# Expert output phase reworked to four PSUM banks and four input slots, its last eight token tiles interleaved with the first attention maxima, and the first feature and value loads moved to the SP queue

A Trainium2 kernel in raw Bass, reviewed for correctness before it was run.

## The reference

~~~python
import numpy as np
import jax
import jax.numpy as jnp
def _softmax(x, axis=-1):
    return jax.nn.softmax(x, axis=axis)
def _gelu(x):
    return jax.nn.gelu(x, approximate=True)
def _silu(x):
    return jax.nn.silu(x)
def _sigmoid(x):
    return jax.nn.sigmoid(x)
def _layernorm(x, axis=-1, eps=1e-05):
    m = jnp.mean(x, axis=axis, keepdims=True)
    v = jnp.var(x, axis=axis, keepdims=True)
    return (x - m) / jnp.sqrt(v + eps)
def _scatter_add(tgt, idx, src, axis=0):
    return tgt.at[idx].add(src)
def _segment_sum(src, seg, n):
    return jax.ops.segment_sum(src, seg, n)
kernel_name = 'mk_prb_d1_jaxref_r4_e87aea'
def setup_inputs(seed: int=0):
    np.random.seed(seed)
    _w = jnp.asarray
    def _L0_attn_setup():
        import jax, jax.numpy as jnp
        import numpy as np
        B, S, D = (2, 512, 256)
        H = 16
        DK = 256
        DV = 256
        EPS = 1e-05
        key = jax.random.key(seed)
        k1, k2, k3, k4 = jax.random.split(key, 4)
        x = jax.random.normal(k1, (B, S, D), dtype=jnp.float32)
        Wq = jax.random.normal(k2, (DK, D), dtype=jnp.float32) * 0.02
        Wk = jax.random.normal(k3, (DK, D), dtype=jnp.float32) * 0.02
        Wv = jax.random.normal(k4, (DV, D), dtype=jnp.float32) * 0.02
        return {'x': x, 'Wq': Wq, 'Wk': Wk, 'Wv': Wv}
    _L0_attn_in = _L0_attn_setup()
    def _L0_ffn_setup():
        import jax, jax.numpy as jnp
        import numpy as np
        D_MODEL = 256
        HIDDEN = 1024
        NUM_EXPERTS = 8
        TOP_K = 2
        key = jax.random.key(seed)
        k_x, k_g, k_in, k_out = jax.random.split(key, 4)
        bound_in = 1.0 / HIDDEN
        bound_out = 1.0 / D_MODEL
        x = jax.random.normal(k_x, (2, 512, D_MODEL), dtype=jnp.float32)
        w_gate = jax.random.uniform(k_g, (NUM_EXPERTS, D_MODEL), dtype=jnp.float32, minval=-D_MODEL ** (-0.5), maxval=D_MODEL ** (-0.5))
        w_in = jax.random.uniform(k_in, (NUM_EXPERTS, HIDDEN, D_MODEL), dtype=jnp.float32, minval=-bound_in, maxval=bound_in)
        w_out = jax.random.uniform(k_out, (NUM_EXPERTS, D_MODEL, HIDDEN), dtype=jnp.float32, minval=-bound_out, maxval=bound_out)
        return {'x': x, 'w_gate': w_gate, 'w_in': w_in, 'w_out': w_out}
    _L0_ffn_in = _L0_ffn_setup()
    _d = {'L0_attn_x': _L0_attn_in['x'], 'L0_attn_Wq': _L0_attn_in['Wq'], 'L0_attn_Wk': _L0_attn_in['Wk'], 'L0_attn_Wv': _L0_attn_in['Wv'], 'L0_ffn_w_gate': _L0_ffn_in['w_gate'], 'L0_ffn_w_in': _L0_ffn_in['w_in'], 'L0_ffn_w_out': _L0_ffn_in['w_out']}
    _x0 = _d['L0_attn_x']
    _d['L0_attn_x'] = jax.random.normal(jax.random.fold_in(jax.random.key(seed), 1), (4, 1024, 256), dtype=_x0.dtype)
    del _x0
    return _d
def reference(L0_attn_x, L0_attn_Wq, L0_attn_Wk, L0_attn_Wv, L0_ffn_w_gate, L0_ffn_w_in, L0_ffn_w_out):
    def _L0_attn_ref(x, Wq, Wk, Wv):
        import jax, jax.numpy as jnp
        import numpy as np
        B, S, D = (2, 512, 256)
        H = 16
        DK = 256
        DV = 256
        EPS = 1e-05
        b, s, d = x.shape
        dkh = DK // H
        dvh = DV // H
        Q = (x @ Wq.T).reshape(H, b, s, dkh)
        K = (x @ Wk.T).reshape(H, b, s, dkh)
        V = (x @ Wv.T).reshape(H, b, s, dvh)
        scores = jnp.einsum('hbqd,hbkd->hbqk', Q, K)
        atten = jax.nn.softmax(scores, axis=-1)
        out = jnp.einsum('hbqk,hbkd->hbqd', atten, V).reshape(b, s, -1)
        y = out + x
        mu = jnp.mean(y, axis=(1, 2), keepdims=True)
        var = jnp.var(y, axis=(1, 2), keepdims=True)
        return (y - mu) / jnp.sqrt(var + EPS)
    def _L0_ffn_ref(x, w_gate, w_in, w_out):
        import jax, jax.numpy as jnp
        import numpy as np
        D_MODEL = 256
        HIDDEN = 1024
        NUM_EXPERTS = 8
        TOP_K = 2
        B, S, D = x.shape
        E = w_in.shape[0]
        xt = x.reshape(-1, D)
        logits = (xt @ w_gate.T).astype(jnp.float32)
        top_logits, top_idx = jax.lax.top_k(logits, TOP_K)
        top_gates = jax.nn.softmax(top_logits, axis=-1).astype(x.dtype)
        gates = (jax.nn.one_hot(top_idx, E, dtype=x.dtype) * top_gates[..., None]).sum(axis=1)
        y = jnp.zeros_like(xt)
        for e in range(E):
            h = xt @ w_in[e].T
            y = y + gates[:, e:e + 1] * (h @ w_out[e].T)
        return y.reshape(B, S, D)
    x = L0_attn_x
    xn = _layernorm(x, axis=-1)
    x = x + _L0_attn_ref(xn, L0_attn_Wq, L0_attn_Wk, L0_attn_Wv) + _L0_ffn_ref(xn, L0_ffn_w_gate, L0_ffn_w_in, L0_ffn_w_out)
    return x
_drawn_inputs = setup_inputs
def setup_inputs(seed=0):
    import zlib
    import numpy as np
    out = dict(_drawn_inputs(seed))
    spreads = {}
    factors = {'L0_attn_Wq': 8.0,
     'L0_attn_Wk': 8.0,
     'L0_attn_Wv': 8.0,
     'L0_ffn_w_gate': 22.411,
     'L0_ffn_w_in': 8.0,
     'L0_ffn_w_out': 8.0}
    for name, (base, spread) in spreads.items():
        noise = np.random.default_rng([zlib.crc32(name.encode()), seed]).standard_normal(out[name].shape)
        drawn = base * np.exp(spread * noise) if base else spread * noise
        out[name] = jnp.asarray(drawn.astype(out[name].dtype))
    for name, factor in factors.items():
        out[name] = (out[name] * factor).astype(out[name].dtype)
    return out
~~~

## The kernel before

This version passed the check below.

Parts that the change does not touch are left out, as marked.

~~~python
import concourse.bass as bass
from concourse import mybir
from contextlib import ExitStack
FP32 = mybir.dt.float32
FP32R = mybir.dt.float32r
BF16 = mybir.dt.bfloat16
ALU = mybir.AluOpType
ACT = mybir.ActivationFunctionType
AX = mybir.AxisListType
P = 128
EPS = 1e-5
BIG = 3e38
def attention_and_experts(nc, x, wq_t, wk_t, wv_t, wg_t, w_in, w_out_t, out):
    BATCH, S, D = x.shape
    T = BATCH * S
    NT = T // P
    KT = D // P
    HEADS = 16
    DH = D // HEADS
    NB = HEADS * BATCH
    TB = T // NB
    G = D // DH
    POS = TB * G
    NKT = POS // P
    HALF = POS // 2
    TC = 4
    CH = TC * P
    NC = T // CH
    BC = CH // TB
    E, HID, _ = w_in.shape
    HU = HID // 2 // P
    VW = DH + 1
    TERMS_Q = (0, 1, 2, 0, 1, 0)
    TERMS_K = (0, 0, 0, 1, 1, 2)
    FR = DH * len(TERMS_Q)
    SR = FR + 3
    SLOTS = 4
    TPB = NT // BATCH
    x_v = x.rearrange("a (t p) d -> p (a t) d", p=P)
    out_v = out.rearrange("a (t p) d -> p (a t) d", p=P)
    qk_d = nc.dram_tensor("qk_d", [2, KT * P, T], FP32, kind="Internal").ap()
    third_d = nc.dram_tensor("third_d", [2, 3, NB * DH, POS], BF16, kind="Internal").ap()
    xth_d = nc.dram_tensor("xth_d", [KT, P, T], FP32, kind="Internal").ap()
    xtl_d = nc.dram_tensor("xtl_d", [KT, P, T], FP32, kind="Internal").ap()
    v_d = nc.dram_tensor("v_d", [T, 2, NKT * VW], FP32, kind="Internal").ap()
    max_d = nc.dram_tensor("max_d", [2, P, 32], BF16, kind="Internal").ap()
    ctx = ExitStack()
    with ctx:
        def sb(name, shape, dt=FP32):
            return ctx.enter_context(nc.sbuf_tensor(name, shape, dt))
        def sem(name, n=None):
            if n is None:
                return ctx.enter_context(nc.semaphore(name))
            return [ctx.enter_context(nc.semaphore(f"{name}{i}")) for i in range(n)]
# ... lines 55 to 84 left out
        oh1 = sb("oh1", [P, NT, E])
        oh2 = sb("oh2", [P, NT, E])
        lm = sb("lm", [P, NT, E])
        gates = sb("gates", [P, NT, E])
        top1 = sb("top1", [P, NT])
        top2 = sb("top2", [P, NT])
        first = sb("first", [P, NT])
        gap = sb("gap", [P, NT])
        ex = sb("ex", [P, NT])
        gs = sb("gs", [P, NT])
        g1 = sb("g1", [P, NT])
        g2 = sb("g2", [P, NT])
        xtth = sb("xtth", [P, 2, KT, P], FP32R)
        xttl = sb("xttl", [P, 2, KT, P], FP32R)
        wp = sb("wp", [P, 4, POS])
        win = [wp[:, 2 * s, :].rearrange("p (h d) -> p h d", h=HU) for s in range(2)]
        wout = [wp[:, 2 * s + 1, :].rearrange("p (h d) -> p h d", h=HU) for s in range(2)]
        dq = [[stage[:, 2 * f:2 * f + 2, :].rearrange("p k t -> p (k t)") for f in range(2)],
              [xnc[:, f].rearrange("p t d -> p (t d)") for f in range(2)]]
        room = [wp[:, i, :] for i in range(4)] + [spare[:, i].rearrange("p t d -> p (t d)") for i in range(2)]
        room = [r.bitcast(BF16)[:, h * POS:(h + 1) * POS] for r in room for h in range(2)]
        third = [[room[6 * p + 3 * f:6 * p + 3 * f + 3] for f in range(2)] for p in range(2)]
        qf = sb("qf", [SR, SLOTS, POS], BF16)
        kf = sb("kf", [SR, SLOTS, POS], BF16)
        vb = sb("vb", [P, 2, NKT, VW])
        negm = sb("negm", [P, 2, NKT])
# ... lines 111 to 118 left out
        dev2 = sb("dev2", [P, BATCH])
        bmean = sb("bmean", [P, BATCH, 2])
        bvar = sb("bvar", [P, BATCH])
        brstd = sb("brstd", [P, BATCH])
        bshift = sb("bshift", [P, BATCH])
        ps = ctx.enter_context(nc.psum_tensor("ps", [P, 8, 512], FP32))
        XT_BANK = (0, 1)
        QK_BANK = (2, 3, 2, 3)
        V_BANK = (5, 6)
        M_BANK = (4, 7)
        MAX_BANK = (0, 2)
        ST_BANK = (4, 5)
        PV_BANK = 6
        TR_BANK = 7
        w_small = sem("w_small")
        x_in = sem("x_in", 2)
        const_step = sem("const_step")
        stats_done = sem("stats_done")
        part_done = sem("part_done")
        mv_done = sem("mv_done")
        veps_done = sem("veps_done")
        rstd_done = sem("rstd_done")
        xn_done = sem("xn_done")
        xn_saved = sem("xn_saved", 2)
        xt_psum = sem("xt_psum", 2)
# ... lines 144 to 159 left out
        gates_done = sem("gates_done")
        dq_in = sem("dq_in", 4)
        hi_done = sem("hi_done", 2)
        r1_done = sem("r1_done", 2)
        mid_done = sem("mid_done", 2)
        lo_done = sem("lo_done", 2)
        third_out = sem("third_out", 4)
        w_in_s = sem("w_in_s", 2)
        first_half = sem("first_half")
        m_ready = sem("m_ready")
        mh_done = sem("mh_done")
        ml_done = sem("ml_done")
        xtt_in = sem("xtt_in", 2)
        y_ready = sem("y_ready", 2)
        ff_step = sem("ff_step", 2)
        att_const = sem("att_const")
        feat_in = sem("feat_in", SLOTS)
        vb_in = sem("vb_in", 2)
        st_ready = sem("st_ready", 2)
        exp_done = sem("exp_done", 2)
        pv_done = sem("pv_done", 4)
        pv_evac = sem("pv_evac")
        max_ready = sem("max_ready", 2)
        max_done = sem("max_done", 2)
        msplit = sem("msplit")
        mt_done = sem("mt_done")
        mrow_out = sem("mrow_out", 2)
# ... lines 187 to 197 left out
        o_out = sem("o_out", 2)
        def feature_loads(n):
            block_rows = bass.ds(n * DH, DH)
            for first_row, terms in ((0, 3), (3, 2), (5, 1)):
                rows = slice(first_row * DH, (first_row + terms) * DH)
                yield qf, rows, third_d[0, 0:terms, block_rows, :]
                yield kf, rows, third_d[1, first_row // 2 if terms < 3 else 0, block_rows, :
                                        ].unsqueeze(0).to_broadcast([terms, DH, POS])
        def value_loads(n, par):
            for o in range(2):
                yield (vb[o * TB:(o + 1) * TB, par].rearrange("p k v -> p (k v)"),
# ... lines 209 to 211 left out
        def _(sp):
            def load_x(c, k, p):
                sp.wait_ge(x_in[p], 16 * k)
                sp.dma_start(acc[:, bass.ds(TC * c, TC), :], x_v[:, bass.ds(TC * c, TC), :]).then_inc(x_in[p], 16)
            def load_weights(e):
                for s in range(2):
                    if s == 0:
                        sp.wait_ge(first_half, e)
                    else:
                        sp.wait_ge(ml_done, KT * e)
                    rows = bass.ds(e * HID + s * HU * P, HU * P)
                    sp.dma_start(win[s], w_in.rearrange("e h d -> (e h) d")[rows, :]
                                 .rearrange("(p h) d -> p h d", h=HU)).then_inc(w_in_s[s], 16)
                    sp.dma_start(wout[s], w_out_t.rearrange("e h d -> (e h) d")[rows, :]
                                 .rearrange("(p h) d -> p h d", h=HU)).then_inc(w_in_s[s], 16)
            load_x(0, 0, 0)
            load_weights(0)
            load_x(1, 0, 1)
            with sp.Fori(1, NC // 2) as k:
                load_x(2 * k, k, 0)
                load_weights(2 * k - 1)
                load_x(2 * k + 1, k, 1)
                load_weights(2 * k)
            load_weights(E - 1)
            for p in range(2):
                sp.wait_ge(xt_stored[p], 32 * NC // 2)
            with sp.Fori(0, NT // 2) as k:
                for p in range(2):
                    sp.wait_ge(y_ready[p], 4 * k)
                    for half, src in ((xtth, xth_d), (xttl, xtl_d)):
                        sp.dma_start(half[:, p].bitcast(FP32), src[:, :, bass.ds((2 * k + p) * P, P)]
                                     .rearrange("k p t -> p k t")).then_inc(xtt_in[p], 16)
            def features(n, slot):
                for dst, rows, source in feature_loads(n):
                    sp.dma_start(dst[rows, slot, :], source).then_inc(feat_in[slot], 16)
            def values(n, par):
                for dst, source in value_loads(n, par):
                    sp.dma_start(dst, source).then_inc(vb_in[par], 16)
            def max_rows(slot, par, nth, gen_in, gen_slot):
                sp.wait_ge(mt_done, nth + 1)
                sp.wait_ge(mrow_in[(slot + 2) % SLOTS], 16 * gen_in)
                sp.dma_start(max_d[par], mt32[:, par]).then_inc(mrow_out[par], 16)
                sp.wait_ge(mrow_out[par], 16 * (gen_slot + 1))
                for c in range(3):
                    sp.dma_start(qf[FR + c:FR + c + 1, slot, :].rearrange("o (t q r) -> o t q r", q=4, r=32),
                                 max_d[par].rearrange("(q c t) r -> c t q r", q=4, c=4)[c:c + 1]
                                 ).then_inc(mrow_in[slot], 16)
            max_rows(0, 0, 0, 0, 0)
            def step(i, u):
                n = SLOTS * i + u
                sp.wait_ge(pv_done[3], 2 * n)
                values(n + 1, (u + 1) % 2)
                m = u + 1
                max_rows(m % SLOTS, m % 2, n + 1, 3 * (i if u == 0 else i + (m - 2) // SLOTS + 1),
                         2 * i + m // 2)
            def step_features(i, u):
                for h in range(2):
                    sp.wait_ge(st_ready[h], NKT * (SLOTS * i + u + 1))
                features(SLOTS * i + u + SLOTS, u)
            with sp.Fori(0, NB // SLOTS - 1) as i:
                for u in range(SLOTS):
# ... lines 273 to 276 left out
            with sp.Fori(0, NC // 2) as k:
                for p in range(2):
                    sp.wait_ge(o_done, 2 * k + p + 1)
                    sp.dma_start(out_v[:, bass.ds(TC * (2 * k + p), TC), :],
                                 spare[:, p]).then_inc(o_out[p], 16)
            for p in range(2):
                sp.wait_ge(o_out[p], 16 * NC // 2)
        @block.gpsimd
        def _(pool):
            nc.gpsimd.memset(ident[:], 0.0).then_inc(const_step, 1)
            nc.gpsimd.memset(onesm[:], 1.0 / P).then_inc(const_step, 1)
            for value, tile in ((-0.5, mhalf), (EPS, epst), (0.0, zero)):
                nc.gpsimd.memset(tile[:], value).then_inc(const_step, 1)
            for e in range(E):
                nc.gpsimd.memset(rank[:, e:e + 1], float(E - e)).then_inc(const_step, 1)
            pool.wait_ge(const_step, 5 + E)
            nc.gpsimd.affine_select(out=ident[:], in_=ident[:], compare_op=ALU.not_equal, fill=1.0,
                                    base=0, pattern=[[-1, P]], channel_multiplier=1).then_inc(const_step, 1)
            with pool.Fori(0, NC // 2) as k:
                for p in range(2):
                    c = 2 * k + p
                    pool.wait_ge(mv_done, 2 * (c + 1))
                    nc.gpsimd.tensor_tensor(veps[:], var[:], epst[:, 0:TC], ALU.add).then_inc(veps_done, 1)
                    pool.wait_ge(veps_done, c + 1)
                    nc.gpsimd.tensor_tensor(rstd[:], veps[:], mhalf[:, 0:TC], ALU.pow).then_inc(rstd_done, 1)
                    pool.wait_ge(xn_done, TC * (c + 1))
                    nc.gpsimd.tensor_tensor(xn[:, bass.ds(TC * c, TC), :], xnc[:, p],
                                            zero[:, 0:TC].unsqueeze(2).to_broadcast([P, TC, D]),
                                            ALU.add).then_inc(xn_saved[p], 1)
            with pool.Fori(0, NC // 2) as k:
                for p in range(2):
# ... lines 308 to 314 left out
            def max_thirds(nth, par, gen):
# ... lines 316 to 318 left out
                c0, c1, c2 = (mpart[:, par, 8 * c:8 * c + 8] for c in range(3))
                nc.gpsimd.tensor_tensor(c0, negm[:, par], zero[:], ALU.add).then_inc(msplit, 1)
                pool.wait_ge(msplit, 4 * nth + 1)
                nc.gpsimd.tensor_tensor(mrest[:, par], negm[:, par], c0, ALU.subtract).then_inc(msplit, 1)
# ... lines 323 to 349 left out
        def _(act):
# ... lines 351 to 390 left out
            def v_store(c):
# ... lines 392 to 394 left out
                act.dma_start(v_d[bass.ds(c * CH, CH)].rearrange("(t p) o f -> p t (o f)", p=P),
                              vstage[:].rearrange("p t o k v -> p t (o k v)")).then_inc(v_stored, 16)
            def chunk(c, following=None):
                qk_out(c)
# ... lines 399 to 416 left out
            def load_qk(c, p, gen):
                for f in range(2):
                    act.wait_ge(third_out[2 * p + f], 48 * gen)
                    for b in range(BC):
                        act.dma_start(dq[p][f][b * DH:(b + 1) * DH].rearrange("d (g t) -> d g t", t=TB),
                                      qk_d[f].rearrange("(g d) t -> d g t", d=DH)
                                      [:, :, bass.ds(c * CH + b * TB, TB)]).then_inc(dq_in[2 * p + f], 16)
            def split_qk(c, p, gen):
                for f in range(2):
# ... lines 426 to 430 left out
                for f in range(2):
                    act.wait_ge(mid_done[f], c + 1)
                    act.wait_ge(lo_done[f], c + 1)
                    for r in range(3):
                        act.dma_start(third_d[f, r, bass.ds(c * P, P), :], third[p][f][r]
                                      ).then_inc(third_out[2 * p + f], 16)
            act.wait_ge(stage_out, 16 * NC)
            for p in range(2):
                act.wait_ge(xn_saved[p], NC // 2)
            act.wait_ge(ml_done, KT * E)
            load_qk(0, 0, 0)
            act.wait_ge(gap_done, 1)
            nc.scalar.activation(ex[:], gap[:], ACT.Exp).then_inc(gexp_done, 1)
            with act.Fori(0, NC // 2 - 1) as k:
                load_qk(2 * k + 1, 1, k)
                split_qk(2 * k, 0, k)
                load_qk(2 * k + 2, 0, k + 1)
                split_qk(2 * k + 1, 1, k)
            load_qk(NC - 1, 1, NC // 2 - 1)
            split_qk(NC - 2, 0, NC // 2 - 1)
            split_qk(NC - 1, 1, NC // 2 - 1)
            for s in third_out:
                act.wait_ge(s, 48 * NC // 2)
            act.wait_ge(v_stored, 16 * NC)
            for dst, source in value_loads(0, 0):
                act.dma_start(dst, source).then_inc(vb_in[0], 16)
            for n in range(SLOTS):
                for dst, rows, source in feature_loads(n):
                    act.dma_start(dst[rows, n, :], source).then_inc(feat_in[n], 16)
            def exps(n, kt):
                for h in range(2):
                    act.wait_ge(pv_done[kt % 4], 2 * n + kt // 4)
                    act.wait_ge(st_ready[h], NKT * n + kt + 1)
                    nc.scalar.activation(wp[:, kt % 4, h * HALF:(h + 1) * HALF], ps[:, ST_BANK[h], :],
                                         ACT.Exp).then_inc(exp_done[h], 1)
            def pv_out_at(i, u):
                n = SLOTS * i + u
                act.wait_ge(pv_done[3], 2 * n + 2)
                act.wait_ge(tr_done, 2 * i + u // 2)
                nc.scalar.copy(ot[:, :, u % 2, :], ps[:, PV_BANK, 0:4 * TB].rearrange("p (g t) -> p g t", t=TB)
                               ).then_inc(pv_evac, 1)
# ... lines 472 to 491 left out
        def _(dve):
            nc.vector.memset(vstage[:, :, :, :, DH:VW], 1.0).then_inc(ones_done, 1)
            def layernorm(c, k, p):
                dve.wait_ge(x_in[p], 16 * (k + 1))
                for t in range(TC):
                    nc.vector.bn_stats(st[:, t, :], acc[:, bass.ds(TC * c + t, 1), :].rearrange("p o d -> p (o d)")
                                       ).then_inc(stats_done, 1)
                dve.wait_ge(stats_done, TC * (c + 1))
                nc.vector.tensor_tensor(part[:, 0], st[:, :, 1], st[:, :, 4], ALU.add).then_inc(part_done, 1)
                nc.vector.tensor_tensor(part[:, 1], st[:, :, 1], st[:, :, 4], ALU.subtract).then_inc(part_done, 1)
                nc.vector.tensor_tensor(part[:, 2], st[:, :, 2], st[:, :, 5], ALU.add).then_inc(part_done, 1)
                dve.wait_ge(part_done, 4 * c + 3)
                nc.vector.tensor_scalar(mean[:], part[:, 0], 0.5, None, ALU.mult).then_inc(mv_done, 1)
                nc.vector.scalar_tensor_tensor(out=part[:, 3], in0=part[:, 1], scalar=0.25, in1=part[:, 1],
                                               op0=ALU.mult, op1=ALU.mult).then_inc(part_done, 1)
                dve.wait_ge(part_done, 4 * c + 4)
                nc.vector.scalar_tensor_tensor(out=var[:], in0=part[:, 2], scalar=1.0 / D, in1=part[:, 3],
                                               op0=ALU.mult, op1=ALU.add).then_inc(mv_done, 1)
                dve.wait_ge(rstd_done, c + 1)
                dve.wait_ge(xt_psum[p], KT * k)
                dve.wait_ge(xn_saved[p], k)
                for t in range(TC):
                    nc.vector.tensor_scalar(xnc[:, p, t, :], acc[:, bass.ds(TC * c + t, 1), :].rearrange("p o d -> p (o d)"),
                                            mean[:, t:t + 1], rstd[:, t:t + 1], ALU.subtract, ALU.mult).then_inc(xn_done, 1)
                dve.wait_ge(xn_done, TC * (c + 1))
            def lo_halves(c, k, p, first=False):
                if not first:
                    dve.wait_ge(v_ready[1], 2 * (c - 1))
# ... lines 520 to 542 left out
            m_lo(0)
            nc.vector.memset(kf[FR:SR, :, :], 1.0).then_inc(att_const, 1)
            nc.vector.memset(mpart[:], 0.0).then_inc(att_const, 1)
            with dve.Fori(0, NC // 2 - 1) as k:
                for p in range(2):
                    chunk(2 * k + p, (k + p, 1 - p), (k + 1, p))
            chunk(NC - 2, (NC // 2 - 1, 1))
            steps = [0]
            def g(instruction):
                instruction.then_inc(gate_step, 1)
                steps[0] += 1
                dve.wait_ge(gate_step, steps[0])
            def wide(a):
                return a[:].unsqueeze(2).to_broadcast([P, NT, E])
            for h in range(2):
                dve.wait_ge(lg_evac[h], 2 * NC)
            dve.wait_ge(const_step, 6 + E)
            def pick(logits, top, onehot):
                g(nc.vector.reduce_max(top[:], logits[:], AX.X))
                g(nc.vector.tensor_tensor(eq[:], logits[:], wide(top), ALU.is_equal))
                g(nc.vector.tensor_tensor(eq[:], eq[:], rank[:].unsqueeze(1).to_broadcast([P, NT, E]), ALU.mult))
                g(nc.vector.reduce_max(first[:], eq[:], AX.X))
                g(nc.vector.tensor_tensor(onehot[:], eq[:], wide(first), ALU.is_equal))
            pick(lg, top1, oh1)
            g(nc.vector.scalar_tensor_tensor(out=lm[:], in0=oh1[:], scalar=-BIG, in1=lg[:], op0=ALU.mult, op1=ALU.add))
            pick(lm, top2, oh2)
            nc.vector.tensor_tensor(gap[:], top2[:], top1[:], ALU.subtract).then_inc(gap_done, 1)
            dve.wait_ge(gexp_done, 1)
            g(nc.vector.tensor_scalar(gs[:], ex[:], 1.0, None, ALU.add))
            g(nc.vector.reciprocal(g1[:], gs[:]))
            g(nc.vector.tensor_tensor(g2[:], ex[:], g1[:], ALU.mult))
            g(nc.vector.tensor_tensor(lm[:], oh1[:], wide(g1), ALU.mult))
            g(nc.vector.tensor_tensor(eq[:], oh2[:], wide(g2), ALU.mult))
            nc.vector.tensor_tensor(gates[:], lm[:], eq[:], ALU.add).then_inc(gates_done, 1)
            dve.wait_ge(gates_done, 1)
            with dve.Fori(0, NT // 2) as k:
                for p in range(2):
                    tile = acc[:, bass.ds(2 * k + p, 1), :].rearrange("p o d -> p (o d)")
                    for e in range(E):
                        if e % 2 == 0:
                            dve.wait_ge(y_ready[p], 4 * k + e // 2 + 1)
                        dve.wait_ge(ff_step[p], E * k + e)
                        nc.vector.scalar_tensor_tensor(
                            out=tile, in0=ps[:, 4 * p + e // 2, (e % 2) * D:(e % 2 + 1) * D],
                            scalar=gates[:, bass.ds(2 * k + p, 1), e:e + 1].rearrange("p o e -> p (o e)"),
                            in1=tile, op0=ALU.mult, op1=ALU.add).then_inc(ff_step[p], 1)
            dve.wait_ge(ff_step[1], E * NT // 2)
            nc.vector.memset(ps[:, PV_BANK, :], 0.0).then_inc(att_const, 1)
            def maxima(nth, slot_gen, par, qt):
                if qt == 0 and slot_gen is not None:
                    dve.wait_ge(msplit, slot_gen)
                dve.wait_ge(max_ready[qt % 2], 4 * nth + qt // 2 + 1)
                b = MAX_BANK[qt % 2]
                nc.vector.tensor_reduce(negm[:, par, qt:qt + 1], ps[:, b:b + 2, :].rearrange("p b c -> p (b c)"),
                                        AX.X, ALU.max, negate=True).then_inc(max_done[qt % 2], 1)
            def max_transpose(nth, par, gen):
                dve.wait_ge(msplit, 4 * (nth + 1))
                dve.wait_ge(mrow_out[par], 16 * gen)
                nc.vector.transpose(mt32[:, par], mpart[:, par]).then_inc(mt_done, 1)
            o = ps[:, TR_BANK, :].rearrange("p (g c v) -> p g c v", g=4, c=4)
# ... lines 603 to 611 left out
            def statistics(pair):
                dve.wait_ge(y_done, pair + 1)
                nc.vector.bn_stats(ystat[:, bass.ds(pair, 1), :].rearrange("p o s -> p (o s)"),
                                   xn[:, bass.ds(pair, 1), :].rearrange("p o d -> p (o d)")).then_inc(ystat_done, 1)
            def step(i, u, pair=None, has_max=True, has_rows=True):
                n = SLOTS * i + u
                for qt in range(NKT):
                    if has_max:
                        maxima(n + 2, 4 * (n + 1), u % 2, qt)
                    if qt == 1 and has_rows:
                        max_transpose(n + 1, (u + 1) % 2, 2 * i + (u + 1) // 2)
                    if pair is not None and u % 2 == 0 and qt == 3:
                        denominators(pair)
                    if pair is not None and u % 2 == 0 and qt == 5:
                        normalise(pair)
                    if pair is not None and u % 2 == 1 and qt == 3:
                        statistics(pair)
            dve.wait_ge(att_const, 3)
            for n in range(2):
                for qt in range(NKT):
                    maxima(n, None, n, qt)
                if n == 0:
                    max_transpose(0, 0, 0)
            for u in range(SLOTS):
                step(0, u, pair=0 if u >= 2 else None)
            with dve.Fori(1, NB // SLOTS - 1) as i:
                for u in range(SLOTS):
                    step(i, u, pair=2 * i + u // 2 - 1)
            last = NB // SLOTS - 1
            for u in range(SLOTS):
                step(last, u, pair=2 * last + u // 2 - 1, has_max=u < 2, has_rows=u < 3)
            denominators(NB // 2 - 1)
            normalise(NB // 2 - 1)
            statistics(NB // 2 - 1)
            dve.wait_ge(ystat_done, NT)
            for b in range(BATCH):
                last_aggr = nc.vector.bn_aggr(bmv[:, b, :], ystat[:, b * TPB:(b + 1) * TPB, :].rearrange("p t s -> p (t s)"))
            last_aggr.then_inc(fin_d, 1)
            dve.wait_ge(fin_pe, 1)
            nc.vector.tensor_copy(bmean[:], ps[:, 0, 0:2 * BATCH].rearrange("p (b s) -> p b s", s=2)).then_inc(fin_d, 1)
            dve.wait_ge(fin_d, 2)
            nc.vector.tensor_tensor(dev2[:], bmv[:, :, 0], bmean[:, :, 0], ALU.subtract).then_inc(fin_d, 1)
            dve.wait_ge(fin_d, 3)
            nc.vector.tensor_tensor(dev2[:], dev2[:], dev2[:], ALU.mult).then_inc(fin_d, 1)
            dve.wait_ge(fin_pe, 2)
            nc.vector.tensor_tensor(bvar[:], bmean[:, :, 1], ps[:, 1, 0:BATCH], ALU.add).then_inc(fin_d, 1)
            dve.wait_ge(fin_d, 5)
            nc.vector.tensor_scalar(bvar[:], bvar[:], EPS, None, ALU.add).then_inc(fin_d, 1)
            dve.wait_ge(fin_pool, 1)
            nc.vector.scalar_tensor_tensor(out=bshift[:], in0=bmean[:, :, 0], scalar=-1.0, in1=brstd[:],
                                           op0=ALU.mult, op1=ALU.mult).then_inc(fin_d, 1)
            with dve.Fori(0, NC // 2) as k:
                for p in range(2):
                    dve.wait_ge(z_done, 2 * k + p + 1)
                    dve.wait_ge(o_out[p], 16 * k)
                    nc.vector.tensor_tensor(spare[:, p], xnc[:, p],
                                            acc[:, bass.ds(TC * (2 * k + p), TC), :], ALU.add).then_inc(o_done, 1)
        @block.tensor
        def _(pe):
            def transposes(c, k, p):
                pe.wait_ge(xn_done, TC * (c + 1))
                pe.wait_ge(xtl_done, KT * c)
                for kt in range(KT):
                    for t in range(TC):
                        last = nc.tensor.transpose(ps[:, XT_BANK[kt], t * P:(t + 1) * P],
                                                   xnc[:, p, t, kt * P:(kt + 1) * P], ident[:])
                    last.then_inc(xt_psum[p], 1)
            def project_qk(c, p):
                pe.wait_ge(xtl_done, KT * (c + 1))
                for o in range(4):
                    pe.wait_ge(qk_evac, 4 * c + o - 1 if o > 1 else 4 * c)
                    products = [(w, v, kt) for w, v in ((wqkh, xth), (wqkh, xtl), (wqkl, xth)) for kt in range(KT)]
                    for i, (w, v, kt) in enumerate(products):
                        last = nc.tensor.matmul(ps[:, QK_BANK[o], :], w[:, o // 2, kt, (o % 2) * P:(o % 2 + 1) * P],
                                                v[:, p, kt, :], start=i == 0, stop=i == len(products) - 1)
                    last.then_inc(qk_ready, 1)
            def project_v(c, p, t):
                bank = V_BANK[t % 2]
                pe.wait_ge(v_evac[t % 2], 2 * c + t // 2)
                pe.wait_ge(lg_evac[t % 2], 2 * c + t // 2)
                products = [(x_t, w, kt) for kt in range(KT) for x_t, w in ((xth, wvgh), (xth, wvgl), (xtl, wvgh))]
                for i, (x_t, w, kt) in enumerate(products):
                    last = nc.tensor.matmul(ps[:, bank, 0:D + E], x_t[:, p, kt, t * P:(t + 1) * P], w[:, kt, :],
                                            start=i == 0, stop=i == len(products) - 1)
                last.then_inc(v_ready[t % 2], 1)
            def expert_product(e, s):
                if s == 0:
                    pe.wait_ge(ml_done, KT * e)
                pe.wait_ge(w_in_s[s], 32 * (e + 1))
                for dh in range(KT):
# ... lines 702 to 705 left out
                    if s == 1:
                        last.then_inc(m_ready, 1)
                    elif dh == KT - 1:
                        last.then_inc(first_half, 1)
            def chunk(c, p, k_next=None):
                project_qk(c, p)
# ... lines 712 to 718 left out
                    expert_product(c + 1, 0)
                    expert_product(c + 1, 1)
            expert_product(0, 0)
            pe.wait_ge(const_step, 6 + E)
            transposes(0, 0, 0)
            expert_product(0, 1)
            pe.wait_ge(w_lo, 2)
            with pe.Fori(0, NC // 2 - 1) as k:
                for p in range(2):
                    chunk(2 * k + p, p, k + p)
            chunk(NC - 2, 0, NC // 2 - 1)
            chunk(NC - 1, 1)
            pe.wait_ge(ml_done, KT * E)
            pe.wait_ge(qk_evac, 4 * NC)
            for h in range(2):
                pe.wait_ge(v_evac[h], 2 * NC)
                pe.wait_ge(lg_evac[h], 2 * NC)
            with pe.Fori(0, NT // 2) as k:
                for p in range(2):
                    pe.wait_ge(xtt_in[p], 32 * (k + 1))
                    pe.wait_ge(ff_step[p], E * k)
                    for j in range(E // 2):
                        products = [(v, m, kt) for kt in range(KT) for v, m in ((xtth, mth), (xtth, mtl), (xttl, mth))]
                        for i, (v, m, kt) in enumerate(products):
                            last = nc.tensor.matmul(ps[:, 4 * p + j, :], v[:, p, kt, :],
                                                    m[:, kt, 2 * j:2 * j + 2, :].rearrange("p e d -> p (e d)"),
                                                    start=i == 0, stop=i == len(products) - 1)
                        last.then_inc(y_ready[p], 1)
            def max_scores(i, u, n, qt):
                if qt == 0:
                    pe.wait_ge(feat_in[u], 96 * (i + 1))
                pe.wait_ge(max_done[qt % 2], 4 * n + qt // 2)
                for h in range(2):
                    last = nc.tensor.matmul(ps[:, MAX_BANK[qt % 2] + h, :], qf[0:FR, u, qt * P:(qt + 1) * P],
                                            kf[0:FR, u, h * HALF:(h + 1) * HALF], start=True, stop=True)
                last.then_inc(max_ready[qt % 2], 1)
            def scores(i, u, n, kt):
                if kt == 0:
                    pe.wait_ge(mrow_in[u], 48 * (i + 1))
                for h in range(2):
                    pe.wait_ge(exp_done[h], NKT * n + kt)
                    nc.tensor.matmul(ps[:, ST_BANK[h], :], kf[0:SR, u, kt * P:(kt + 1) * P],
                                     qf[0:SR, u, h * HALF:(h + 1) * HALF], start=True, stop=True
                                     ).then_inc(st_ready[h], 1)
            def sum_values(n, par, gen, kt):
                if kt == 0:
                    pe.wait_ge(vb_in[par], 32 * (gen + 1))
                    pe.wait_ge(pv_evac, n)
                for h in range(2):
                    pe.wait_ge(exp_done[h], NKT * n + kt + 1)
                for j in range(4):
                    last = nc.tensor.matmul(ps[32 * j:32 * j + VW, PV_BANK, 0:POS // 4], vb[:, par, kt, :],
                                            wp[:, kt % 4, j * (POS // 4):(j + 1) * (POS // 4)],
                                            start=kt == 0, stop=kt == NKT - 1, tile_position=(0, 32 * j))
                last.then_inc(pv_done[kt % 4], 1)
            def to_token_rows(pair):
                pe.wait_ge(pv_evac, 2 * pair + 2)
                pe.wait_ge(norm_done, pair)
                for g in range(4):
                    last = nc.tensor.transpose(ps[:, TR_BANK, g * P:(g + 1) * P],
                                               ot[:, g].rearrange("p b t -> p (b t)"), ident[:])
                last.then_inc(tr_done, 1)
            def step(i, u, pair=None, before=True, has_max=True):
                n = SLOTS * i + u
                for kt in range(0, NKT, 2):
                    scores(i, u, n, kt)
                    if has_max:
                        for t in (kt, kt + 1):
                            max_scores(i + (u + 2) // SLOTS, (u + 2) % SLOTS, n + 2, t)
                    scores(i, u, n, kt + 1)
                    for t in (kt - 2, kt - 1):
                        if kt:
                            sum_values(n, u % 2, 2 * i + u // 2, t)
                        elif before:
                            sum_values(n - 1, (u - 1) % 2, 2 * i + (u - 1) // 2, NKT + t)
                    if kt == 2 and pair is not None:
                        to_token_rows(pair)
            for p in range(2):
                pe.wait_ge(ff_step[p], E * NT // 2)
            pe.wait_ge(att_const, 2)
            for n in range(2):
                for qt in range(NKT):
                    max_scores(0, n, n, qt)
            pe.wait_ge(att_const, 3)
            for u in range(SLOTS):
                step(0, u, pair=0 if u == 2 else None, before=u > 0)
            with pe.Fori(1, NB // SLOTS - 1) as i:
                for u in range(SLOTS):
                    step(i, u, pair=2 * i + u // 2 - 1 if u % 2 == 0 else None)
            last_i = NB // SLOTS - 1
            for u in range(SLOTS):
                step(last_i, u, pair=2 * last_i + u // 2 - 1 if u % 2 == 0 else None, has_max=u < 2)
            for t in (NKT - 2, NKT - 1):
                sum_values(NB - 1, 1, NB // 2 - 1, t)
            to_token_rows(NB // 2 - 1)
# ... lines 814 to 816 left out
            pe.wait_ge(fin_d, 4)
            nc.tensor.matmul(ps[:, 1, 0:BATCH], onesm[:], dev2[:], start=True, stop=True).then_inc(fin_pe, 1)
def build(nc, arrays, out_shape):
    args = [nc.dram_tensor(name, a.shape, mybir.dt.from_np(a.dtype), kind="ExternalInput").ap()
            for name, a in arrays.items()]
    result = nc.dram_tensor("result", out_shape, FP32, kind="ExternalOutput").ap()
# ... lines 823 to 844 left out
~~~

## The change

The change overlaps the tail of the mixture-of-experts phase with the start of attention. Expert outputs now use only PSUM banks 4 to 7, so banks 0 to 3 are free for the row-maximum scores of the first two head blocks, which run between the last eight token tiles. The transposed inputs get four slots instead of two, and top-2 gating starts on the first seven chunks before the last one is evacuated. The first feature and value loads move from the ACT queue to SP, where the feature loads wait for the first chunk of split Q/K to be in DRAM.

~~~diff
--- before.py
+++ after.py
@@ -35,8 +35,10 @@
     FR = DH * len(TERMS_Q)
     SR = FR + 3
     SLOTS = 4
     TPB = NT // BATCH
+    XS = 4
+    Y1 = NT - NKT
     x_v = x.rearrange("a (t p) d -> p (a t) d", p=P)
     out_v = out.rearrange("a (t p) d -> p (a t) d", p=P)
     qk_d = nc.dram_tensor("qk_d", [2, KT * P, T], FP32, kind="Internal").ap()
     third_d = nc.dram_tensor("third_d", [2, 3, NB * DH, POS], BF16, kind="Internal").ap()
@@ -93,10 +95,10 @@
         ex = sb("ex", [P, NT])
         gs = sb("gs", [P, NT])
         g1 = sb("g1", [P, NT])
         g2 = sb("g2", [P, NT])
-        xtth = sb("xtth", [P, 2, KT, P], FP32R)
-        xttl = sb("xttl", [P, 2, KT, P], FP32R)
+        xtth = sb("xtth", [P, XS, KT, P], FP32R)
+        xttl = sb("xttl", [P, XS, KT, P], FP32R)
         wp = sb("wp", [P, 4, POS])
         win = [wp[:, 2 * s, :].rearrange("p (h d) -> p h d", h=HU) for s in range(2)]
         wout = [wp[:, 2 * s + 1, :].rearrange("p (h d) -> p h d", h=HU) for s in range(2)]
         dq = [[stage[:, 2 * f:2 * f + 2, :].rearrange("p k t -> p (k t)") for f in range(2)],
@@ -127,8 +129,9 @@
         V_BANK = (5, 6)
         M_BANK = (4, 7)
         MAX_BANK = (0, 2)
         ST_BANK = (4, 5)
+        Y_BANK = (4, 5, 6, 7)
         PV_BANK = 6
         TR_BANK = 7
         w_small = sem("w_small")
         x_in = sem("x_in", 2)
@@ -168,11 +171,11 @@
         first_half = sem("first_half")
         m_ready = sem("m_ready")
         mh_done = sem("mh_done")
         ml_done = sem("ml_done")
-        xtt_in = sem("xtt_in", 2)
-        y_ready = sem("y_ready", 2)
-        ff_step = sem("ff_step", 2)
+        xtt_in = sem("xtt_in", XS)
+        y_ready = sem("y_ready", E // 2)
+        ff_added = sem("ff_added", E // 2)
         att_const = sem("att_const")
         feat_in = sem("feat_in", SLOTS)
         vb_in = sem("vb_in", 2)
         st_ready = sem("st_ready", 2)
@@ -234,14 +237,20 @@
                 load_weights(2 * k)
             load_weights(E - 1)
             for p in range(2):
                 sp.wait_ge(xt_stored[p], 32 * NC // 2)
-            with sp.Fori(0, NT // 2) as k:
-                for p in range(2):
-                    sp.wait_ge(y_ready[p], 4 * k)
-                    for half, src in ((xtth, xth_d), (xttl, xtl_d)):
-                        sp.dma_start(half[:, p].bitcast(FP32), src[:, :, bass.ds((2 * k + p) * P, P)]
-                                     .rearrange("k p t -> p k t")).then_inc(xtt_in[p], 16)
+            def load_xt(t, slot):
+                for half, src in ((xtth, xth_d), (xttl, xtl_d)):
+                    sp.dma_start(half[:, slot].bitcast(FP32), src[:, :, bass.ds(t * P, P)]
+                                 .rearrange("k p t -> p k t")).then_inc(xtt_in[slot], 16)
+            def next_xt(t, slot):
+                sp.wait_ge(y_ready[-1], t - XS + 1)
+                load_xt(t, slot)
+            for t in range(XS):
+                load_xt(t, t)
+            with sp.Fori(1, Y1 // XS) as k:
+                for slot in range(XS):
+                    next_xt(XS * k + slot, slot)
             def features(n, slot):
                 for dst, rows, source in feature_loads(n):
                     sp.dma_start(dst[rows, slot, :], source).then_inc(feat_in[slot], 16)
             def values(n, par):
@@ -255,9 +264,19 @@
                 for c in range(3):
                     sp.dma_start(qf[FR + c:FR + c + 1, slot, :].rearrange("o (t q r) -> o t q r", q=4, r=32),
                                  max_d[par].rearrange("(q c t) r -> c t q r", q=4, c=4)[c:c + 1]
                                  ).then_inc(mrow_in[slot], 16)
+            for f in range(2):
+                sp.wait_ge(third_out[f], 48)
+            for n in range(SLOTS):
+                features(n, n)
+            for t in range(Y1, NT):
+                next_xt(t, t % XS)
+            sp.wait_ge(v_stored, 16 * NC)
+            values(0, 0)
             max_rows(0, 0, 0, 0, 0)
+            for s in third_out:
+                sp.wait_ge(s, 48 * NC // 2)
             def step(i, u):
                 n = SLOTS * i + u
                 sp.wait_ge(pv_done[3], 2 * n)
                 values(n + 1, (u + 1) % 2)
@@ -448,16 +467,8 @@
                 split_qk(2 * k + 1, 1, k)
             load_qk(NC - 1, 1, NC // 2 - 1)
             split_qk(NC - 2, 0, NC // 2 - 1)
             split_qk(NC - 1, 1, NC // 2 - 1)
-            for s in third_out:
-                act.wait_ge(s, 48 * NC // 2)
-            act.wait_ge(v_stored, 16 * NC)
-            for dst, source in value_loads(0, 0):
-                act.dma_start(dst, source).then_inc(vb_in[0], 16)
-            for n in range(SLOTS):
-                for dst, rows, source in feature_loads(n):
-                    act.dma_start(dst[rows, n, :], source).then_inc(feat_in[n], 16)
             def exps(n, kt):
                 for h in range(2):
                     act.wait_ge(pv_done[kt % 4], 2 * n + kt // 4)
                     act.wait_ge(st_ready[h], NKT * n + kt + 1)
@@ -553,20 +564,25 @@
                 steps[0] += 1
                 dve.wait_ge(gate_step, steps[0])
             def wide(a):
                 return a[:].unsqueeze(2).to_broadcast([P, NT, E])
-            for h in range(2):
-                dve.wait_ge(lg_evac[h], 2 * NC)
             dve.wait_ge(const_step, 6 + E)
-            def pick(logits, top, onehot):
-                g(nc.vector.reduce_max(top[:], logits[:], AX.X))
-                g(nc.vector.tensor_tensor(eq[:], logits[:], wide(top), ALU.is_equal))
-                g(nc.vector.tensor_tensor(eq[:], eq[:], rank[:].unsqueeze(1).to_broadcast([P, NT, E]), ALU.mult))
-                g(nc.vector.reduce_max(first[:], eq[:], AX.X))
-                g(nc.vector.tensor_tensor(onehot[:], eq[:], wide(first), ALU.is_equal))
-            pick(lg, top1, oh1)
-            g(nc.vector.scalar_tensor_tensor(out=lm[:], in0=oh1[:], scalar=-BIG, in1=lg[:], op0=ALU.mult, op1=ALU.add))
-            pick(lm, top2, oh2)
+            def pick(rows, logits, top, onehot):
+                n = rows.stop - rows.start
+                def wide(a):
+                    return a.unsqueeze(2).to_broadcast([P, n, E])
+                g(nc.vector.reduce_max(top[:, rows], logits[:, rows], AX.X))
+                g(nc.vector.tensor_tensor(eq[:, rows], logits[:, rows], wide(top[:, rows]), ALU.is_equal))
+                g(nc.vector.tensor_tensor(eq[:, rows], eq[:, rows], rank[:].unsqueeze(1).to_broadcast([P, n, E]), ALU.mult))
+                g(nc.vector.reduce_max(first[:, rows], eq[:, rows], AX.X))
+                g(nc.vector.tensor_tensor(onehot[:, rows], eq[:, rows], wide(first[:, rows]), ALU.is_equal))
+            for chunks, rows in ((NC - 1, slice(0, NT - TC)), (NC, slice(NT - TC, NT))):
+                for h in range(2):
+                    dve.wait_ge(lg_evac[h], 2 * chunks)
+                pick(rows, lg, top1, oh1)
+                g(nc.vector.scalar_tensor_tensor(out=lm[:, rows], in0=oh1[:, rows], scalar=-BIG, in1=lg[:, rows],
+                                                 op0=ALU.mult, op1=ALU.add))
+                pick(rows, lm, top2, oh2)
             nc.vector.tensor_tensor(gap[:], top2[:], top1[:], ALU.subtract).then_inc(gap_done, 1)
             dve.wait_ge(gexp_done, 1)
             g(nc.vector.tensor_scalar(gs[:], ex[:], 1.0, None, ALU.add))
             g(nc.vector.reciprocal(g1[:], gs[:]))
@@ -574,21 +590,24 @@
             g(nc.vector.tensor_tensor(lm[:], oh1[:], wide(g1), ALU.mult))
             g(nc.vector.tensor_tensor(eq[:], oh2[:], wide(g2), ALU.mult))
             nc.vector.tensor_tensor(gates[:], lm[:], eq[:], ALU.add).then_inc(gates_done, 1)
             dve.wait_ge(gates_done, 1)
-            with dve.Fori(0, NT // 2) as k:
-                for p in range(2):
-                    tile = acc[:, bass.ds(2 * k + p, 1), :].rearrange("p o d -> p (o d)")
-                    for e in range(E):
-                        if e % 2 == 0:
-                            dve.wait_ge(y_ready[p], 4 * k + e // 2 + 1)
-                        dve.wait_ge(ff_step[p], E * k + e)
+            def add_experts(t, banks):
+                tile = acc[:, bass.ds(t, 1), :].rearrange("p o d -> p (o d)")
+                for j in banks:
+                    dve.wait_ge(y_ready[j], t + 1)
+                    if j:
+                        dve.wait_ge(ff_added[j - 1], 2 * t + 2)
+                    for h in range(2):
+                        if h:
+                            dve.wait_ge(ff_added[j], 2 * t + 1)
+                        e = 2 * j + h
                         nc.vector.scalar_tensor_tensor(
-                            out=tile, in0=ps[:, 4 * p + e // 2, (e % 2) * D:(e % 2 + 1) * D],
-                            scalar=gates[:, bass.ds(2 * k + p, 1), e:e + 1].rearrange("p o e -> p (o e)"),
-                            in1=tile, op0=ALU.mult, op1=ALU.add).then_inc(ff_step[p], 1)
-            dve.wait_ge(ff_step[1], E * NT // 2)
-            nc.vector.memset(ps[:, PV_BANK, :], 0.0).then_inc(att_const, 1)
+                            out=tile, in0=ps[:, Y_BANK[j], h * D:(h + 1) * D],
+                            scalar=gates[:, bass.ds(t, 1), e:e + 1].rearrange("p o e -> p (o e)"),
+                            in1=tile, op0=ALU.mult, op1=ALU.add).then_inc(ff_added[j], 1)
+            with dve.Fori(0, Y1) as t:
+                add_experts(t, range(E // 2))
             def maxima(nth, slot_gen, par, qt):
                 if qt == 0 and slot_gen is not None:
                     dve.wait_ge(msplit, slot_gen)
                 dve.wait_ge(max_ready[qt % 2], 4 * nth + qt // 2 + 1)
@@ -625,14 +644,16 @@
                     if pair is not None and u % 2 == 0 and qt == 5:
                         normalise(pair)
                     if pair is not None and u % 2 == 1 and qt == 3:
                         statistics(pair)
-            dve.wait_ge(att_const, 3)
             for n in range(2):
                 for qt in range(NKT):
+                    add_experts(Y1 + NKT // 2 * n + qt // 2, range(qt % 2 * 2, qt % 2 * 2 + 2))
                     maxima(n, None, n, qt)
-                if n == 0:
-                    max_transpose(0, 0, 0)
+                    if n == 1 and qt == 1:
+                        max_transpose(0, 0, 0)
+            dve.wait_ge(ff_added[-1], 2 * NT)
+            nc.vector.memset(ps[:, PV_BANK, :], 0.0).then_inc(att_const, 1)
             for u in range(SLOTS):
                 step(0, u, pair=0 if u >= 2 else None)
             with dve.Fori(1, NB // SLOTS - 1) as i:
                 for u in range(SLOTS):
@@ -727,24 +748,25 @@
                 for p in range(2):
                     chunk(2 * k + p, p, k + p)
             chunk(NC - 2, 0, NC // 2 - 1)
             chunk(NC - 1, 1)
+            def y_bank(t, slot, j):
+                pe.wait_ge(ff_added[j], 2 * t)
+                products = [(v, m, kt) for kt in range(KT) for v, m in ((xtth, mth), (xtth, mtl), (xttl, mth))]
+                for i, (v, m, kt) in enumerate(products):
+                    last = nc.tensor.matmul(ps[:, Y_BANK[j], :], v[:, slot, kt, :],
+                                            m[:, kt, 2 * j:2 * j + 2, :].rearrange("p e d -> p (e d)"),
+                                            start=i == 0, stop=i == len(products) - 1)
+                last.then_inc(y_ready[j], 1)
             pe.wait_ge(ml_done, KT * E)
-            pe.wait_ge(qk_evac, 4 * NC)
             for h in range(2):
                 pe.wait_ge(v_evac[h], 2 * NC)
                 pe.wait_ge(lg_evac[h], 2 * NC)
-            with pe.Fori(0, NT // 2) as k:
-                for p in range(2):
-                    pe.wait_ge(xtt_in[p], 32 * (k + 1))
-                    pe.wait_ge(ff_step[p], E * k)
+            with pe.Fori(0, Y1 // XS) as k:
+                for slot in range(XS):
+                    pe.wait_ge(xtt_in[slot], 32 * (k + 1))
                     for j in range(E // 2):
-                        products = [(v, m, kt) for kt in range(KT) for v, m in ((xtth, mth), (xtth, mtl), (xttl, mth))]
-                        for i, (v, m, kt) in enumerate(products):
-                            last = nc.tensor.matmul(ps[:, 4 * p + j, :], v[:, p, kt, :],
-                                                    m[:, kt, 2 * j:2 * j + 2, :].rearrange("p e d -> p (e d)"),
-                                                    start=i == 0, stop=i == len(products) - 1)
-                        last.then_inc(y_ready[p], 1)
+                        y_bank(XS * k + slot, slot, j)
             def max_scores(i, u, n, qt):
                 if qt == 0:
                     pe.wait_ge(feat_in[u], 96 * (i + 1))
                 pe.wait_ge(max_done[qt % 2], 4 * n + qt // 2)
@@ -792,13 +814,17 @@
                         elif before:
                             sum_values(n - 1, (u - 1) % 2, 2 * i + (u - 1) // 2, NKT + t)
                     if kt == 2 and pair is not None:
                         to_token_rows(pair)
-            for p in range(2):
-                pe.wait_ge(ff_step[p], E * NT // 2)
+            pe.wait_ge(qk_evac, 4 * NC)
             pe.wait_ge(att_const, 2)
             for n in range(2):
                 for qt in range(NKT):
+                    t = Y1 + NKT // 2 * n + qt // 2
+                    if qt % 2 == 0:
+                        pe.wait_ge(xtt_in[t % XS], 32 * (t // XS + 1))
+                    for j in range(qt % 2 * 2, qt % 2 * 2 + 2):
+                        y_bank(t, t % XS, j)
                     max_scores(0, n, n, qt)
             pe.wait_ge(att_const, 3)
             for u in range(SLOTS):
                 step(0, u, pair=0 if u == 2 else None, before=u > 0)
~~~

## The check

The check is the build for the chip, then a run in the instruction-level simulator with its race detector on. The run must end, and the outputs must be finite and agree with the reference within bounds. The ways it can end:

A. it passes
B. a data race: two accesses to the same memory (SBUF, PSUM or DRAM) that nothing orders, a PSUM bank conflict among them
C. a semaphore race: a wait that different increments can meet, or an increment or clear that is not ordered with a wait and can change what the wait sees
D. deadlock or hang: instructions wait on each other for ever, whether the build finds the cycle, the simulator stops, or the run times out
E. NaN or inf turns up in an output or on the way
F. wrong values: finite, but they differ from the reference by more than the check allows
G. a read of memory that was never written or still holds another tile's data, or an access out of bounds
H. the build refuses the kernel: no space, an operand or instruction that the hardware rules do not allow, or a check of the builder such as low-precision accumulation
I. the chip stops the program with an error

## The review, before the run

Sizes: NT = 32, NKT = 8, NC = 8, E = 8, POS = 1024, Y1 = 24, XS = 4.

**Buffers shared between the Q/K split and attention (highest risk).** `room` is built from the four rows of `wp` plus `spare`. Viewed as BF16, rooms 0 to 7 are `wp[:, 0]` to `wp[:, 3]`.
- Even chunks stage their thirds in rooms 0 to 5, that is `wp` rows 0 to 2. Odd chunks use rooms 6 to 11, and rooms 6 and 7 are `wp[:, 3]`.
- ACT sends them out with `act.dma_start(third_d[f, r, ...], third[p][f][r]).then_inc(third_out[2 * p + f], 16)`.
- ACT later writes the same bytes in `exps`: `nc.scalar.activation(wp[:, kt % 4, ...], ..., ACT.Exp)`.

The old code had ACT wait `third_out >= 48 * NC // 2` (192) on all four semaphores before any `exps`. The change removes that wait from ACT.

What remains on ACT is `load_qk`. Its last calls, for chunks 6 and 7, wait for 48 * 3 = 144. The fourth generation, the stores of chunks 6 and 7, is waited for by nothing on ACT.

SP does wait for 192, but only after `max_rows(0, 0, 0, 0, 0)`. The path into `exps(0, 0)` is:
- `st_ready >= 1`, from `scores(0, 0, 0, 0)`;
- `mrow_in[0] >= 48`, from the DMAs of that same `max_rows` call, issued before SP's wait;
- `att_const >= 3`, from DVE after the expert sums.

Before this point SP has only seen `third_out[0]` and `third_out[1]` at 48, which is chunk 0. Pool's `lo_done` precedes the last stores, so Pool's progress says nothing about their completion. No shown path therefore orders the reads of `wp` by chunk 6's stores before `exps(0, 0)` to `exps(0, 2)`. The same holds for chunk 7's stores and `exps(0, 3)`. Issuing a DMA earlier in ACT's program is not completion; the Trainium skill's page "DMA: Bandwidth & Descriptors" makes the full semaphore count the sign that data has landed. In time the stores probably finish long before, but ordering is what a race detector asks for.

**First features.** Blocks 0 to 3 are rows 0 to 63 of `third_d`, inside chunk 0. Three stores per `f` give 48, and chunk 2's stores follow ACT's own wait for 48. Safe. Later `features` calls follow SP's full wait.

**xtt slots.** Each tile adds 32 to its slot, and PE waits `32 * (t // XS + 1)`. Reuse waits `y_ready[-1] >= t - XS + 1`, which is the last product of tile t-4. Safe.

**Banks 4 to 7.** PE waits `ff_added[j] >= 2 * t`. DVE waits `y_ready[j] >= t + 1` and chains additions through `ff_added[j - 1] >= 2 * t + 2`. The earlier M and V users are closed by `ml_done`, `v_evac` and `lg_evac`. Safe.

**Banks 0 to 3.** `qk_evac >= 4 * NC` now precedes the first `max_scores`; transposes are closed by `xtl_done`. Safe.

**PV_BANK memset.** It follows `ff_added[-1] >= 64`, which implies bank 6 was read. PE's `att_const >= 3` covers scores, PV and transposes. Safe.

**mpart after DVE's `att_const` wait went.** PE waits for 2 before `max_scores`, and `maxima` waits on `max_ready`, so the memset is still ordered before Pool and the transpose.

**Deadlock.** PE and DVE walk the same (n, qt) order. `max_transpose(0)` at n = 1, qt = 1 needs Pool's four splits, which need finished maxima. A hidden Pool wait for `att_const` 3 would close a cycle, but Pool has no need of one. SP's loads of tiles 24 to 31 need `y_ready[3]` at 21 to 28, all reachable.

**Gating split.** Rows 0 to 27 wait for 14 per parity and rows 28 to 31 for 16. Shapes match and every step is chained by `g`. Safe.

**Space.** The slots add 4 KiB per partition to a nearly full SBUF, roughly 205 KiB by estimate. Some risk, because allocations are hidden.

**Numerics.** The order of sums per tile is unchanged.

Least trusted place: the first writes to `wp` by `exps`, without ACT's removed `third_out` wait.

A 14%, B 73%, C 2%, D 4%, E 1%, F 1%, G 1%, H 4%, I 0%

Forecast: B

## The result

The version failed with a data race.

~~~text
RaceCondition: Single-core race (core 0)
WRITE(wp) without proper synchronization with prior op READ(wp) that updates third_out0 to 160, but this WRITE only waited on third_out0 >= 144. The prior op is SDMA packets on HWDGE queue of Activation (qActDynamicHW) engines 0,1,2,3,4,5,6,7,8,9,10,11,12,13,14,15 (#200 on engine 0).
Prior Instruction I-1456 : ACT DMACopy wait:S[lo_done0]>=7 out=[dt.bfloat16@third_d_set+786432:[[1024, 128], [1, 1024]]] in=[dt.bfloat16@wp_set:[[8192, 128], [1, 1024]]] queue=qActDynamicHW mode=Copy oob_is_err=True cce_op=AluOpType.bypass single_packet=False ant_dge_precooked=True  update:S[third_out0]+=16
Current Instruction I-1484 : ACT Activation wait:S[st_ready0]>=1 out=[dt.float32@wp_set:[[4096, 128], [1, 512]]] in=[dt.float32@ps_set+2048:[[4096, 128], [1, 512]], 0, 1, 0] func=ActivationFunctionType.Exp  update:S[exp_done0]++1
~~~

## The repair

A later version passed the same check. Against the failing version:

~~~diff
--- before.py
+++ after.py
@@ -462,18 +462,20 @@
             nc.scalar.activation(ex[:], gap[:], ACT.Exp).then_inc(gexp_done, 1)
             with act.Fori(0, NC // 2 - 1) as k:
                 load_qk(2 * k + 1, 1, k)
                 split_qk(2 * k, 0, k)
                 load_qk(2 * k + 2, 0, k + 1)
                 split_qk(2 * k + 1, 1, k)
             load_qk(NC - 1, 1, NC // 2 - 1)
             split_qk(NC - 2, 0, NC // 2 - 1)
             split_qk(NC - 1, 1, NC // 2 - 1)
+            for s in third_out:
+                act.wait_ge(s, 48 * NC // 2)
             def exps(n, kt):
                 for h in range(2):
                     act.wait_ge(pv_done[kt % 4], 2 * n + kt // 4)
                     act.wait_ge(st_ready[h], NKT * n + kt + 1)
                     nc.scalar.activation(wp[:, kt % 4, h * HALF:(h + 1) * HALF], ps[:, ST_BANK[h], :],
                                          ACT.Exp).then_inc(exp_done[h], 1)
             def pv_out_at(i, u):
                 n = SLOTS * i + u
                 act.wait_ge(pv_done[3], 2 * n + 2)
@@ -558,43 +560,41 @@
                 for p in range(2):
                     chunk(2 * k + p, (k + p, 1 - p), (k + 1, p))
             chunk(NC - 2, (NC // 2 - 1, 1))
             steps = [0]
             def g(instruction):
                 instruction.then_inc(gate_step, 1)
                 steps[0] += 1
                 dve.wait_ge(gate_step, steps[0])
             def wide(a):
-                return a[:].unsqueeze(2).to_broadcast([P, NT, E])
+                return a.unsqueeze(2).to_broadcast([P, a.shape[1], E])
             dve.wait_ge(const_step, 6 + E)
             def pick(rows, logits, top, onehot):
                 n = rows.stop - rows.start
-                def wide(a):
-                    return a.unsqueeze(2).to_broadcast([P, n, E])
                 g(nc.vector.reduce_max(top[:, rows], logits[:, rows], AX.X))
                 g(nc.vector.tensor_tensor(eq[:, rows], logits[:, rows], wide(top[:, rows]), ALU.is_equal))
                 g(nc.vector.tensor_tensor(eq[:, rows], eq[:, rows], rank[:].unsqueeze(1).to_broadcast([P, n, E]), ALU.mult))
                 g(nc.vector.reduce_max(first[:, rows], eq[:, rows], AX.X))
                 g(nc.vector.tensor_tensor(onehot[:, rows], eq[:, rows], wide(first[:, rows]), ALU.is_equal))
             for chunks, rows in ((NC - 1, slice(0, NT - TC)), (NC, slice(NT - TC, NT))):
                 for h in range(2):
                     dve.wait_ge(lg_evac[h], 2 * chunks)
                 pick(rows, lg, top1, oh1)
                 g(nc.vector.scalar_tensor_tensor(out=lm[:, rows], in0=oh1[:, rows], scalar=-BIG, in1=lg[:, rows],
                                                  op0=ALU.mult, op1=ALU.add))
                 pick(rows, lm, top2, oh2)
             nc.vector.tensor_tensor(gap[:], top2[:], top1[:], ALU.subtract).then_inc(gap_done, 1)
             dve.wait_ge(gexp_done, 1)
             g(nc.vector.tensor_scalar(gs[:], ex[:], 1.0, None, ALU.add))
             g(nc.vector.reciprocal(g1[:], gs[:]))
             g(nc.vector.tensor_tensor(g2[:], ex[:], g1[:], ALU.mult))
-            g(nc.vector.tensor_tensor(lm[:], oh1[:], wide(g1), ALU.mult))
-            g(nc.vector.tensor_tensor(eq[:], oh2[:], wide(g2), ALU.mult))
+            g(nc.vector.tensor_tensor(lm[:], oh1[:], wide(g1[:]), ALU.mult))
+            g(nc.vector.tensor_tensor(eq[:], oh2[:], wide(g2[:]), ALU.mult))
             nc.vector.tensor_tensor(gates[:], lm[:], eq[:], ALU.add).then_inc(gates_done, 1)
             dve.wait_ge(gates_done, 1)
             def add_experts(t, banks):
                 tile = acc[:, bass.ds(t, 1), :].rearrange("p o d -> p (o d)")
                 for j in banks:
                     dve.wait_ge(y_ready[j], t + 1)
                     if j:
                         dve.wait_ge(ff_added[j - 1], 2 * t + 2)
                     for h in range(2):
~~~

## Which parts matter

Each of these was run through the same check:

- only the part of the repair at lines 471 to 471 (from `def exps(n, kt):`) of the failing version: passed the check
- only the part of the repair at lines 571 to 572 (from `def wide(a):`) of the failing version: was refused by the build ("AssertionError: Failed to broadcast [[32, 128], [1, 28], [1, 1]] to [128, 32, 8] /   line 502, in attention_and_experts: @block.vector /   line 579, in _: pick(rows, lg, top1, oh1)")
- only the part of the repair at lines 590 to 591 (from `g(nc.vector.tensor_tensor(lm[:], oh1[:], wide(g1), ALU.mult))`) of the failing version: failed with a data race, as before

## Why

The fault is a write-after-read race on `wp`. ACT's DMA stores of the split Q/K thirds read it, and ACT's own `exps` writes it.

**How the bytes are shared.** `room` views the four rows of `wp`, then `spare`, as BF16 halves of 1024 elements. `third[0][0]` is rooms 0 to 2, so `third[0][0][0]` is the first 2048 bytes of `wp[:, 0]`. `exps(0, 0)` with h = 0 writes `wp[:, 0, 0:HALF]`, which is 512 FP32 values, exactly the same 2048 bytes.

**Matching the message.**
- The prior instruction waits `lo_done0 >= 7`, and `split_qk` waits `lo_done[f] >= c + 1`, so c = 6.
- Its destination offset 786432 is 6 * 128 * 1024, which is chunk 6 with f = 0 and r = 0.
- Chunk 6 is the fourth chunk with p = 0. Three earlier chunks of three stores each leave `third_out[0]` at 144, and this store raises it to 160.
- The current instruction is the activation with `st_ready0 >= 1`, which is `exps(0, 0)`, h = 0.

**Why only 144 was waited for.** The highest wait on `third_out[0]` left in ACT's program is in `load_qk(2 * k + 2, 0, k + 1)` at k = 2, where 48 * 3 = 144. The failing version deleted the loop that waited for 48 * NC // 2 = 192 on every `third_out`.

That loop had at least two effects. It held back the first reads of `third_d`, which moved to SP, and it held back `exps` until the stores had finished reading `wp`. The first effect now has its own wait on SP. The second lost its wait.

SP's wait for 192 cannot stand in. It comes after `max_rows(0, 0, 0, 0, 0)`, whose DMAs raise `mrow_in[0]` and let `scores` for block 0, and so `exps(0, 0)`, go ahead. SP's earlier waits reach only 48, on `third_out[0]` and `third_out[1]`. Issuing the store earlier on ACT does not order its completion before a later ACT instruction.

**The repair.** It puts `for s in third_out:` / `act.wait_ge(s, 48 * NC // 2)` back on ACT just before `exps`. After it, every store has finished reading its source before `exps` writes `wp`. This orders the two accesses, so it is a cure and not a silencing.

That part alone passed the check. It therefore also covers the overlaps that the message does not name: the other two rooms of `third[0][0]` in `wp[:, 0]` and `wp[:, 1]`, `third[0][1]` in `wp[:, 1]` and `wp[:, 2]`, and two rooms of `third[1][0]` in `wp[:, 3]`.

The changes to `wide` have nothing to do with the race. Removing the inner `wide` alone was refused by the build, because `pick` then used the outer one with `NT` = 32 against 28 rows. Changing only the calls to `wide(g1[:])` and `wide(g2[:])` left the same race. The `v_stored` wait did not need to return to ACT: the repaired versions pass without it there.

**Not settled.** By the printed layout `third[1][1]` lies wholly in `spare`, so the wait on `third_out[3]` is not needed for `wp`. Whether waiting on the other three alone would pass is not run. Whether SP's own 192 wait is still needed is also not run.

## On a chip

It could do harm on a chip: if `exps` overwrote `wp` before the last stores had read it, exponentials would be stored to `third_d` as pieces of Q or K, and later head blocks would get wrong scores. The Trainium skill's page "DMA: Bandwidth & Descriptors" supports this, since only a full completion count shows that a DMA is finished and earlier issue alone does not. How often the timing would allow it is not shown by anything here.

## The review in hindsight

The review named the cause and the letter. The deciding step was to ask what else the deleted ACT wait had protected, then to look for another path: "The fourth generation, the stores of chunks 6 and 7, is waited for by nothing on ACT." It also placed SP's wait correctly as "only after `max_rows(0, 0, 0, 0, 0)`". The tool's 144 and 160 agree with its count, and the colliding instruction is the first one it listed, `exps(0, 0)`.

One supporting remark goes further than the printed code. "Pool's `lo_done` precedes the last stores" assigns that semaphore to Pool, while no printed line shows who raises it. The conclusion does not depend on that, because `split_qk` waits for `lo_done` before it issues the stores, whoever raises it. The gating split, the bank reuse and the slot counts that it called safe were all kept by the repair, which passed.

## What to carry to other kernels

When a wait moves from one engine to another together with the instructions it stood before, list everything that followed it on the old engine, including writes to buffers that alias the DMA's source. A wait before reading a DMA's destination often also protects the reuse of its source, and each needs its own ordering path. Issuing a DMA earlier on the same engine does not order its read before that engine's later compute write; the writer can wait for the full completion count, as the repair does here on ACT, and a wait on another engine helps only if it lies on the path to the write.
